# Perceiver layer with quantised context product, self-attention and routed low-rank experts

A Trainium2 kernel in raw Bass, and a series of changes to it. Each change is traced through the code, then its result is given.

The kernel normalises and quantises `x`, multiplies it by eight quantised context chunks, and then runs layer norm, self-attention, an output projection and a base layer with routed LoRA experts. Sync loads each context or weight chunk as four pieces into `raw`, Scalar scales the context or rounds weights into `w_hi`, and Vector writes the quantised context or the remainder `w_lo`. Tensor multiplies each piece into PSUM banks, and Scalar and Vector read the banks out while the next piece is prepared. Counting semaphores order every hand-over: `ctx_in`, `ctx_scaled`, `ctx_rounded`, `ctx_quantised` and `ctx_used` for the context, and `weights_in`, `w_hi_ready`, `w_ready` and `w_used` for the weights.

## The inputs

The reference program's inputs, by name, type and shape:

~~~text
x: float32 [2, 128, 2048]
ctx_4096: float32 [2, 2048, 2048]
L0_xattn_x1_scale: float32 [1]
L0_xattn_x1_zp: float32 [1]
L0_xattn_x2_scale: float32 [1]
L0_xattn_x2_zp: float32 [1]
L0_attn_attn_qkvw: float32 [2048, 6144]
L0_attn_attn_qkvb: float32 [6144]
L0_attn_attn_ow: float32 [2048, 2048]
L0_attn_attn_ob: float32 [2048]
L0_ffn_W_base: float32 [2048, 2048]
L0_ffn_b_base: float32 [2048]
L0_ffn_W_router: float32 [8, 2048]
L0_ffn_A: float32 [8, 16, 2048]
L0_ffn_B: float32 [8, 2048, 16]
~~~

## The kernel

This version passes the check below. Parts that the changes do not touch are left out, as marked.

~~~python
import concourse.bass as bass
from concourse import mybir
from contextlib import ExitStack
B, T, D = 2, 128, 2048
P = 128
HEADS, HD = 32, 64
EXPERTS, RANK = 8, 16
LORA_SCALING = 32.0 / RANK
EPS = 1e-5
KT = D // P
COLS = 512
CH = D // COLS
PIECES = 4
KP = KT // PIECES
PIECE = KP * COLS
GROUPS = 4
TILES = 4
AW = EXPERTS * RANK + EXPERTS
SCALE = HD ** -0.5
ROUND = 1.5 * 2.0 ** 23
QMAX, QMID = 255.0, 128.0
CTX_PIECES = B * CH * PIECES
OW0, BASE0, LORA = 12, 16, 17
WEIGHT_CHUNKS = 21
def perceiver_layer(nc, x_in, ctx_pieces, quant_in, qkv_pieces, qk_bias_in, v_bias_in, ow_pieces, ob_in,
                    base_pieces, base_bias_in, aw_pieces, expert_b_in, out):
    fp32, f32r, bf16, u32 = mybir.dt.float32, mybir.dt.float32r, mybir.dt.bfloat16, mybir.dt.uint32
    ALU = mybir.AluOpType
    ACT = mybir.ActivationFunctionType
    AX = mybir.AxisListType
    ctx = ExitStack()
    with ctx:
        def sb(name, shape, dt=fp32):
            return ctx.enter_context(nc.sbuf_tensor(name, shape, dt))
        def sem(name):
            return ctx.enter_context(nc.semaphore(name))
        x = sb("x", [P, B, D])
        xT_hi = sb("xT_hi", [P, KT, B * T], f32r)
        xT_lo = sb("xT_lo", [P, KT, B * T], f32r)
        attT_hi = sb("attT_hi", [P, KT, B * T], f32r)
        attT_lo = sb("attT_lo", [P, KT, B * T], f32r)
        raw = sb("raw", [P, PIECES, PIECE])
        w_hi = sb("w_hi", [P, PIECES, PIECE], f32r)
        w_lo = sb("w_lo", [P, PIECES, PIECE], f32r)
        group = sb("group", [P, 3, 1024])
        qT = group[:, 0, :].rearrange("p (t n) -> p t n", t=TILES)
        kT = group[:, 1, :].rearrange("p (t n) -> p t n", t=TILES)
        v = group[:, 2, :].rearrange("p (b n) -> p b n", b=B)
        xn = group[:, 0:2, :].rearrange("p a n -> p (a n)")
        xq = group[:, 2, :].bitcast(bf16)
        soft = sb("soft", [P, 4, COLS])
        probs = soft[:, 0:2, :]
        probsT = soft[:, 2:4, :]
        xqT = soft[:, :, :].rearrange("p a n -> p (a n)").bitcast(bf16).rearrange(
            "p (b k t) -> p b k t", b=B, k=KT)
        h_part = soft[:, 0, :]
        h = soft[:, 1, :]
        hwT = soft[:, 2, 0:B * T].rearrange("p (b t) -> p b t", b=B)
        rows = sb("rows", [P, 2, D])
        ctx_q = rows[:, :, :].rearrange("p a n -> p (a n)").bitcast(bf16).rearrange(
            "p (s n) -> p s n", s=PIECES)
        expert_b = rows[:, 1, :]
        col_term = sb("col_term", [P, COLS])
        ident = sb("ident", [P, P])
# ... lines 65 to 67 left out
        quant = sb("quant", [P, 4])
        inv_s1, inv_s2, off1, off2, s12, col_scale, off12 = (sb(n, [P, 1]) for n in (
            "inv_s1", "inv_s2", "off1", "off2", "s12", "col_scale", "off12"))
        row_term = sb("row_term", [P, B])
        row_sum = sb("row_sum", [P, B])
# ... lines 73 to 80 left out
            "top_prob", "route_exp", "route_prob", "one_hot", "combine"))
        top_id = sb("top_id", [P, B, EXPERTS], u32)
        top_idf = sb("top_idf", [P, B, EXPERTS])
        route_max, route_sum, route_inv, top2_sum, top2_inv = (sb(n, [P, B]) for n in (
            "route_max", "route_sum", "route_inv", "top2_sum", "top2_inv"))
        top2_weight = sb("top2_weight", [P, B, 2])
        ps = ctx.enter_context(nc.psum_tensor("ps", [P, 8, COLS], fp32))
        SET_A, SET_B = 0, 2
        SCORES, PROBST, ATT = 4, 6, 7
        x_in_done = [sem(f"x_in_done{b}") for b in range(B)]
        quant_in_done = sem("quant_in_done")
        qk_bias_done = sem("qk_bias_done")
        ctx_in = [sem(f"ctx_in{j}") for j in range(PIECES)]
        weights_in = [sem(f"weights_in{j}") for j in range(PIECES)]
        row_in = [sem(f"row_in{i}") for i in range(2)]
        constants = sem("constants")
        ident_zero = sem("ident_zero")
        setup = sem("setup")
        quant_ready = sem("quant_ready")
        root_arg, root_done = sem("root_arg"), sem("root_done")
        xq_affine = sem("xq_affine")
        xq_scaled = sem("xq_scaled")
        xq_ready = sem("xq_ready")
        xq_summed = sem("xq_summed")
        xq_turned = sem("xq_turned")
        xqT_ready = sem("xqT_ready")
        ctx_scaled = sem("ctx_scaled")
        ctx_rounded = sem("ctx_rounded")
        ctx_quantised = sem("ctx_quantised")
        ctx_used = sem("ctx_used")
        col_ready = sem("col_ready")
# ... lines 112 to 122 left out
        qk_stored = sem("qk_stored")
        v_stored = sem("v_stored")
        scored = sem("scored")
        max_ready, neg_max_ready = sem("max_ready"), sem("neg_max_ready")
# ... lines 127 to 137 left out
        h_part_ready = sem("h_part_ready")
        h_ready = sem("h_ready")
        route_exps = sem("route_exps")
        route_arg = sem("route_arg")
        route = sem("route")
        hw_ready = sem("hw_ready")
        hw_turned = sem("hw_turned")
        hwT_ready = sem("hwT_ready")
        out_summed = sem("out_summed")
        out_ready = sem("out_ready")
        stored = sem("stored")
        block = ctx.enter_context(nc.Block())
        def columns(n):
            return bass.ds(n * COLS, COLS)
        @block.sync
        def _(sp):
            sp.dma_start(quant[:, :], quant_in.partition_broadcast(P)).then_inc(quant_in_done, 16)
            sp.dma_start(x[:, 0, :], x_in[0, :, :]).then_inc(x_in_done[0], 16)
            def ctx_piece(c, j, first=False):
                if not first:
                    sp.wait_ge(ctx_quantised, (c - 1) * PIECES + j + 1)
                sp.dma_start(raw[:, j, :], ctx_pieces[c, j, :, :]).then_inc(ctx_in[j], 16)
            for j in range(PIECES):
                ctx_piece(0, j, first=True)
            sp.dma_start(x[:, 1, :], x_in[1, :, :]).then_inc(x_in_done[1], 16)
            sp.dma_start(qk_bias[:, :], qk_bias_in).then_inc(qk_bias_done, 16)
            with sp.Fori(1, B * CH) as c:
                for j in range(PIECES):
                    ctx_piece(c, j)
            def weight_piece(source, c, w, j):
                sp.wait_ge(w_ready, (w - 1) * PIECES + j + 1)
                width = source.shape[-1]
                sp.dma_start(raw[:, j, 0:width], source[c, j, :, :]).then_inc(weights_in[j], 16)
            for j in range(PIECES):
                sp.wait_ge(ctx_quantised, CTX_PIECES - PIECES + j + 1)
                sp.dma_start(raw[:, j, :], qkv_pieces[0, j, :, :]).then_inc(weights_in[j], 16)
            with sp.Fori(1, OW0) as c:
                for j in range(PIECES):
                    weight_piece(qkv_pieces, c, c, j)
            with sp.Fori(0, CH) as c:
                for j in range(PIECES):
                    weight_piece(ow_pieces, c, c + OW0, j)
            for j in range(PIECES):
                weight_piece(base_pieces, 0, BASE0, j)
            for j in range(PIECES):
                weight_piece(aw_pieces, 0, LORA, j)
            with sp.Fori(1, CH) as c:
                for j in range(PIECES):
                    weight_piece(base_pieces, c, c + LORA, j)
            for c in range(CH):
                for b in range(B):
                    sp.wait_ge(out_ready, 2 * c + b + 1)
                    sp.dma_start(out[b, :, c * COLS:(c + 1) * COLS], x[:, b, c * COLS:(c + 1) * COLS])\
                      .then_inc(stored, 16)
            sp.wait_ge(stored, 16 * CH * B)
        @block.gpsimd
        def _(pool):
            pool.memset(ident_bf[:, :], 0.0).then_inc(ident_zero, 1)
            pool.memset(ident[:, :], 0.0).then_inc(ident_zero, 1)
            pool.memset(ones_bf[:, :], 1.0).then_inc(constants, 1)
            for e in range(EXPERTS):
                ins = pool.memset(expert_ids[:, e:e + 1], float(e))
            ins.then_inc(constants, 1)
            pool.wait_ge(ident_zero, 2)
            for m in (ident_bf, ident):
                pool.affine_select(out=m[:, :], in_=m[:, :], compare_op=ALU.not_equal, fill=1.0, base=0,
                                   pattern=[[-1, P]], channel_multiplier=1).then_inc(constants, 1)
            pool.wait_ge(ctx_used, CTX_PIECES)
            pool.dma_start(rows[:, 0, :], v_bias_in.partition_broadcast(P)).then_inc(row_in[0], 16)
            pool.dma_start(rows[:, 1, :], ob_in.partition_broadcast(P)).then_inc(row_in[1], 16)
            pool.wait_ge(row_in[1], 16)
            for b in range(B):
                pool.wait_ge(normalised, b + 1)
                pool.tensor_tensor(x[:, b, :], x[:, b, :], rows[:, 1, :], ALU.add).then_inc(bias_added, 1)
            pool.wait_ge(bias_added, B)
            pool.dma_start(expert_b, expert_b_in).then_inc(row_in[1], 16)
            pool.wait_ge(v_stored, GROUPS)
            pool.dma_start(rows[:, 0, :], base_bias_in.partition_broadcast(P)).then_inc(row_in[0], 16)
            pool.wait_ge(row_in[0], 32)
            for b in range(B):
                pool.wait_ge(normalised, B + b + 1)
                pool.tensor_tensor(x[:, b, :], x[:, b, :], rows[:, 0, :], ALU.add).then_inc(bias_added, 1)
        @block.scalar
        def _(act):
            def ln_root(k, b):
                act.wait_ge(root_arg, k)
                act.activation(root[:, b:b + 1], var_eps[:, b:b + 1], ACT.Sqrt).then_inc(root_done, 1)
            def xq_scale_shift(b):
                act.wait_ge(xq_affine, b + 1)
                if b:
                    act.wait_ge(xq_summed, b)
                act.activation(xn, x[:, b, :], ACT.Identity, scale=xq_scale[:, b:b + 1],
                               bias=xq_bias[:, b:b + 1]).then_inc(xq_scaled, 1)
            def xq_sums(b):
                act.wait_ge(xq_ready, b + 1)
                act.activation(xn, xq, ACT.Copy, accum_out=row_sum[:, b:b + 1]).then_inc(xq_summed, 1)
            def xq_copies(b):
                for i in range(2):
                    act.wait_ge(xq_turned, 2 * b + i + 1)
                    act.activation(xqT[:, b, 8 * i:8 * i + 8, :].rearrange("p k t -> p (k t)"),
                                   ps[:, 4 + 2 * b + i, :].bitcast(bf16), ACT.Copy).then_inc(xqT_ready, 1)
            def ctx_scale(c, j):
                act.wait_ge(ctx_in[j], 16 * (c + 1))
                act.activation(raw[:, j, :], raw[:, j, :], ACT.Identity, scale=inv_s2[:, 0:1],
                               bias=quant[:, 3:4]).then_inc(ctx_scaled, 1)
            def ctx_columns(b, n):
                c = b * CH + n
                act.wait_ge(ctx_used, PIECES * (c + 1))
                if not (b == 0 and isinstance(n, int) and n == 0):
                    act.wait_ge(x1_sum, c)
                act.activation(col_term[:, :], ps[:, bass.ds(2 * n + 1, 1), :].rearrange("p a n -> p (a n)"),
                               ACT.Identity, scale=col_scale[:, 0:1],
                               bias=row_term[:, b:b + 1]).then_inc(col_ready, 1)
            def xT_round(k, b):
                for i in range(4):
                    act.wait_ge(xn_turned, k + i + 1)
                    act.activation(xT_hi[:, 4 * i:4 * i + 4, b * T:(b + 1) * T],
                                   ps[:, 4 + i, :].rearrange("p (k t) -> p k t", k=4), ACT.Copy)\
                       .then_inc(xT_hi_ready, 1)
            def ctx_chunk(b, n):
                ctx_scale(b * CH + n, 0)
                ctx_scale(b * CH + n, 1)
                ctx_columns(b, n - 1)
                ctx_scale(b * CH + n, 2)
                ctx_scale(b * CH + n, 3)
# ... lines 263 to 267 left out
                ctx_scale(0, j)
            xq_sums(0)
            ln_root(2, 1)
            ctx_scale(1, 0)
            ctx_scale(1, 1)
            xq_scale_shift(1)
            act.wait_ge(quant_ready, 2)
            ctx_columns(0, 0)
            ctx_scale(1, 2)
            ctx_scale(1, 3)
            xq_sums(1)
            xq_copies(1)
            with act.Fori(2, CH) as n:
                ctx_chunk(0, n)
            act.wait_ge(quant_ready, 3)
            ctx_scale(CH, 0)
            ctx_scale(CH, 1)
            ctx_columns(0, CH - 1)
            ctx_scale(CH, 2)
            ctx_scale(CH, 3)
            ln_root(3, 0)
            ctx_chunk(1, 1)
            xT_round(0, 0)
            with act.Fori(2, CH) as n:
                ctx_chunk(1, n)
            def split(w, j, used=None, width=PIECE):
                act.wait_ge(weights_in[j], 16 * (w + 1))
                if used is not None:
                    act.wait_ge(w_used, used)
                if width == PIECE:
                    dst, src = w_hi[:, j, :], raw[:, j, :]
                else:
                    dst = w_hi[:, j, 0:2 * width].rearrange("p (k c) -> p k c", k=KP)[:, :, 0:AW]
                    src = raw[:, j, 0:width].rearrange("p (k c) -> p k c", k=KP)
                act.activation(dst, src, ACT.Copy).then_inc(w_hi_ready, 1)
            def split_next(w, j):
                split(w + 1, j, PIECES * w + j + 1)
            def store_qk(which, g, w, guard=None):
                act.wait_ge(w_used, PIECES * (w + 1))
                if guard is not None:
                    act.wait_ge(*guard)
                dst, first = (qT, SET_A) if which == 0 else (kT, SET_B)
                for t in range(TILES):
                    ins = act.activation(dst[:, t, :], ps[:, first + t // 2, 256 * (t % 2):256 * (t % 2) + 256],
                                         ACT.Identity, bias=qk_bias[:, bass.ds(which * KT + g * TILES + t, 1)])
                ins.then_inc(qk_stored, 1)
            def exps(g, q):
                act.wait_ge(neg_max_ready, 4 * g + q + 1)
                if q >= 2:
                    act.wait_ge(probs_turned, 4 * g + q - 1)
                for t in range(TILES):
                    ins = act.activation(probs[:, q % 2, t * T:(t + 1) * T],
                                         ps[:, SCORES + q % 2, t * T:(t + 1) * T], ACT.Exp, scale=SCALE,
                                         bias=neg_max[:, q, t:t + 1], accum_out=exp_sum[:, q, t:t + 1])
                ins.then_inc(exp_ready, 1)
            def copy_probsT(g, q):
                act.wait_ge(probs_turned, 4 * g + q + 1)
                if q >= 2:
                    act.wait_ge(att_done, 2 * g + 1)
                act.activation(probsT[:, q % 2, :], ps[:, PROBST, :], ACT.Copy).then_inc(probsT_ready, 1)
            def att_round(g, b):
                act.wait_ge(att_done, 2 * g + b + 1)
                act.activation(attT_hi[:, bass.ds(g * TILES, TILES), b * T:(b + 1) * T],
                               ps[:, ATT, :].rearrange("p (t n) -> p t n", t=TILES), ACT.Copy)\
                   .then_inc(att_hi_ready, 1)
            split(0, 0)
            ctx_columns(1, CH - 1)
            split(0, 1)
            ln_root(4, 1)
            split(0, 2)
            split(0, 3)
            xT_round(4, 1)
            act.wait_ge(qk_bias_done, 16)
            for j in range(PIECES):
                split_next(0, j)
            for j in range(PIECES - 1):
                split_next(1, j)
            store_qk(0, 0, 1, (xn_turned, 8))
# ... lines 346 to 350 left out
            def attention_1(g, w):
                exps(g, 0)
                exps(g, 1)
                split_next(w, 0)
                copy_probsT(g, 0)
                exps(g, 2)
                split_next(w, 1)
                copy_probsT(g, 1)
                exps(g, 3)
                split_next(w, 2)
                att_round(g, 0)
                copy_probsT(g, 2)
            with act.Fori(1, GROUPS) as g:
                wq = 3 * g
                attention_1(g - 1, wq)
# ... lines 366 to 408 left out
        def _(dve):
            steps = [0]
            def step(ins):
                steps[0] += 1
                ins.then_inc(setup, 1)
                dve.wait_ge(setup, steps[0])
            def ln_start(k, b):
                step(dve.bn_aggr(mean_var[:, b, :], stats[:, b, :, :].rearrange("p c s -> p (c s)")))
                dve.tensor_scalar(var_eps[:, b:b + 1], mean_var[:, b, 1:2], EPS, None, ALU.add)\
                   .then_inc(root_arg, 1)
            def ln_finish(k, b):
                dve.wait_ge(root_done, k)
                s = slice(b, b + 1)
                step(dve.reciprocal(inv_root[:, s], root[:, s]))
                step(dve.tensor_scalar(better[:, s], var_eps[:, s], inv_root[:, s], root[:, s], ALU.mult, ALU.add))
                step(dve.tensor_scalar(better[:, s], better[:, s], 0.5, None, ALU.mult))
                step(dve.reciprocal(rstd[:, s], better[:, s]))
            def normalise(b):
                dve.tensor_scalar(xn, x[:, b, :], mean_var[:, b, 0:1], rstd[:, b:b + 1], ALU.subtract, ALU.mult)\
                   .then_inc(normalised, 1)
            def quant_terms():
                dve.wait_ge(quant_in_done, 16)
                dve.reciprocal(inv_s1[:, :], quant[:, 0:1])
                dve.tensor_scalar(off1[:, :], quant[:, 1:2], -1.0, QMID, ALU.mult, ALU.add)
                dve.tensor_scalar(off2[:, :], quant[:, 3:4], -1.0, QMID, ALU.mult, ALU.add)
                step(dve.tensor_tensor(s12[:, :], quant[:, 0:1], quant[:, 2:3], ALU.mult))
                step(dve.tensor_tensor(off12[:, :], s12[:, :], off2[:, :], ALU.mult))
                dve.tensor_tensor(col_scale[:, :], s12[:, :], off1[:, :], ALU.mult)
                dve.reciprocal(inv_s2[:, :], quant[:, 2:3]).then_inc(quant_ready, 1)
            def to_integers(dst, a):
                return dve.tensor_scalar(dst, a, ROUND, ROUND + QMID, ALU.add, ALU.subtract)
            def cut(a):
                return dve.tensor_scalar(a, a, -QMID, QMAX - QMID, ALU.max, ALU.min)
            def ln1_start(b):
                dve.wait_ge(x_in_done[b], 16)
                for n in range(CH):
                    ins = dve.bn_stats(stats[:, b, n, :], x[:, b, n * COLS:(n + 1) * COLS])
                step(ins)
                ln_start(b + 1, b)
            def ln1_affine(b):
                ln_finish(b + 1, b)
                s = slice(b, b + 1)
                step(dve.tensor_scalar(xq_scale[:, s], rstd[:, s], inv_s1[:, 0:1], None, ALU.mult))
                step(dve.tensor_scalar(xq_bias[:, s], xq_scale[:, s], mean_var[:, b, 0:1], -1.0, ALU.mult, ALU.mult))
                dve.tensor_scalar(xq_bias[:, s], xq_bias[:, s], quant[:, 1:2], None, ALU.add).then_inc(xq_affine, 1)
            def ln1_quantise(b):
                dve.wait_ge(xq_scaled, b + 1)
                if b:
                    dve.wait_ge(xq_turned, 2)
                step(to_integers(xq, xn))
                cut(xq).then_inc(xq_ready, 1)
            quant_terms()
            ln1_start(0)
            ln1_affine(0)
            ln1_quantise(0)
            def ctx_round(c, j, first):
                dve.wait_ge(ctx_scaled, PIECES * c + j + 1)
                if not first:
                    dve.wait_ge(ctx_used, PIECES * (c - 1) + j + 1)
                to_integers(ctx_q[:, j, :], raw[:, j, :]).then_inc(ctx_rounded, 1)
            def ctx_cut(c, j):
                dve.wait_ge(ctx_rounded, PIECES * c + j + 1)
                cut(ctx_q[:, j, :]).then_inc(ctx_quantised, 1)
            def ctx_pair(c, j, first=False):
                ctx_round(c, j, first)
                ctx_round(c, j + 1, first)
                ctx_cut(c, j)
                ctx_cut(c, j + 1)
            def x1_update(b, n):
                c = b * CH + n
                dve.wait_ge(col_ready, c + 1)
                dve.scalar_tensor_tensor(out=col_term[:, :],
                                         in0=ps[:, bass.ds(2 * n, 1), :].rearrange("p a n -> p (a n)"),
                                         scalar=s12[:, 0:1], in1=col_term[:, :], op0=ALU.mult, op1=ALU.add)\
                   .then_inc(x1_sum, 1)
                dve.wait_ge(x1_sum, c + 1)
                dve.tensor_tensor(x[:, b, columns(n)], x[:, b, columns(n)], col_term[:, :], ALU.add)\
                   .then_inc(x1_ready, 1)
                dve.wait_ge(x1_ready, c + 1)
                dve.bn_stats(stats[:, b, bass.ds(n, 1), :].rearrange("p a s -> p (a s)"), x[:, b, columns(n)])\
                   .then_inc(x1_stats, 1)
            def row_terms(b):
                dve.wait_ge(xq_summed, b + 1)
                step(dve.tensor_scalar(row_term[:, b:b + 1], off1[:, :], float(D), row_sum[:, b:b + 1],
                                       ALU.mult, ALU.add))
                dve.tensor_scalar(row_term[:, b:b + 1], row_term[:, b:b + 1], off12[:, 0:1], None,
                                  ALU.mult).then_inc(quant_ready, 1)
            def ctx_chunk(b, n):
                ctx_pair(b * CH + n, 0)
                x1_update(b, n - 1)
                ctx_pair(b * CH + n, 2)
            ctx_pair(0, 0, first=True)
            ctx_pair(0, 2, first=True)
            row_terms(0)
            ln1_start(1)
            ctx_pair(1, 0)
            ln1_affine(1)
            x1_update(0, 0)
            ctx_pair(1, 2)
            ln1_quantise(1)
            row_terms(1)
            with dve.Fori(2, CH) as n:
                ctx_chunk(0, n)
            ctx_pair(CH, 0)
            x1_update(0, CH - 1)
            dve.wait_ge(x1_stats, CH)
            ln_start(3, 0)
            ctx_pair(CH, 2)
            ln_finish(3, 0)
            dve.wait_ge(xq_turned, 2 * B)
            normalise(0)
            def xT_rest(k, b):
                for i in range(4):
                    dve.wait_ge(xT_hi_ready, k + i + 1)
                    part = xT_hi[:, 4 * i:4 * i + 4, b * T:(b + 1) * T].bitcast(fp32)
                    dve.tensor_tensor(xT_lo[:, 4 * i:4 * i + 4, b * T:(b + 1) * T],
                                      ps[:, 4 + i, :].rearrange("p (k t) -> p k t", k=4), part,
                                      ALU.subtract).then_inc(xT_ready, 1)
            ctx_chunk(1, 1)
            xT_rest(0, 0)
            with dve.Fori(2, CH) as n:
                ctx_chunk(1, n)
            def split(w, j, width=PIECE):
                dve.wait_ge(w_hi_ready, PIECES * w + j + 1)
                if width == PIECE:
                    dst, src, hi = w_lo[:, j, :], raw[:, j, :], w_hi[:, j, :].bitcast(fp32)
                else:
                    both = w_hi[:, j, 0:2 * width].rearrange("p (k c) -> p k c", k=KP)
                    dst, hi = both[:, :, AW:2 * AW], both[:, :, 0:AW].bitcast(fp32)
                    src = raw[:, j, 0:width].rearrange("p (k c) -> p k c", k=KP)
                dve.tensor_tensor(dst, src, hi, ALU.subtract).then_inc(w_ready, 1)
            split(0, 0)
            x1_update(1, CH - 1)
            dve.wait_ge(x1_stats, 2 * CH)
            ln_start(4, 1)
            split(0, 1)
            ln_finish(4, 1)
            dve.wait_ge(xn_turned, 4)
            normalise(1)
            split(0, 2)
            split(0, 3)
            xT_rest(4, 1)
            def store_v(g, w, bank):
                dve.wait_ge(w_used, PIECES * (w + 1))
                for b in range(B):
                    ins = dve.tensor_tensor(v[:, b, :], ps[:, bank + b, :], rows[:, 0, columns(g)], ALU.add)
                ins.then_inc(v_stored, 1)
            dve.wait_ge(row_in[0], 16)
            for j in range(PIECES - 1):
                split(1, j)
            store_v(0, 0, SET_B)
            split(1, 3)
            for j in range(PIECES):
                split(2, j)
            for j in range(PIECES):
                split(3, j)
            def maxima(g, q):
                dve.wait_ge(scored, 4 * g + q + 1)
                dve.tensor_reduce(row_max[:, q, :], ps[:, SCORES + q % 2, :].rearrange("p (t n) -> p t n", t=TILES),
                                  AX.X, ALU.max).then_inc(max_ready, 1)
                dve.wait_ge(max_ready, 4 * g + q + 1)
                dve.tensor_scalar(neg_max[:, q, :], row_max[:, q, :], -SCALE, None, ALU.mult)\
                   .then_inc(neg_max_ready, 1)
            def divide_by_sums(g, q):
                dve.wait_ge(exp_ready, 4 * g + q + 1)
                dve.reciprocal(inv_sum[:, q, :], exp_sum[:, q, :]).then_inc(inv_sum_ready, 1)
                dve.wait_ge(inv_sum_ready, 4 * g + q + 1)
                for t in range(TILES):
                    part = probs[:, q % 2, t * T:(t + 1) * T]
                    ins = dve.tensor_scalar(part, part, inv_sum[:, q, t:t + 1], None, ALU.mult)
                ins.then_inc(probs_ready, 1)
            def att_rest(g, b):
                dve.wait_ge(att_hi_ready, 2 * g + b + 1)
                dve.tensor_tensor(attT_lo[:, bass.ds(g * TILES, TILES), b * T:(b + 1) * T],
                                  ps[:, ATT, :].rearrange("p (t n) -> p t n", t=TILES),
                                  attT_hi[:, bass.ds(g * TILES, TILES), b * T:(b + 1) * T].bitcast(fp32),
                                  ALU.subtract).then_inc(att_ready, 1)
            def attention_1(g, w):
# ... lines 587 to 610 left out
            updates = [0]
            def x2_update(w, c, b, bank, used=None):
                dve.wait_ge(w_used, PIECES * (w + 1) if used is None else used)
                xc = x[:, b, c * COLS:(c + 1) * COLS]
                dve.tensor_tensor(xc, xc, ps[:, bank, :], ALU.add).then_inc(x2_ready, 1)
                updates[0] += 1
                dve.wait_ge(x2_ready, updates[0])
                dve.bn_stats(stats[:, b, c, :], xc).then_inc(x2_stats, 1)
# ... lines 619 to 630 left out
                split(OW0 + 3, j)
            for b in range(B):
                x2_update(OW0 + 2, 2, b, SET_B + b)
            split(OW0 + 3, 3)
            dve.wait_ge(m0_done, 1)
            x2_update(OW0 + 3, 3, 0, SET_A, used=PIECES * (OW0 + 3))
            dve.wait_ge(x2_stats, 2 * CH - 1)
            ln_start(5, 0)
            ln_finish(5, 0)
            normalise(0)
            split(BASE0, 0)
            split(BASE0, 1)
            split(BASE0, 2)
            xT_rest(8, 0)
            x2_update(OW0 + 3, 3, 1, SET_A + 1)
            dve.wait_ge(x2_stats, 2 * CH)
            ln_start(6, 1)
            split(BASE0, 3)
            ln_finish(6, 1)
            dve.wait_ge(xn_turned, 12)
            normalise(1)
            xT_rest(12, 1)
            for j in range(PIECES):
                split(LORA, j, width=KP * AW)
            for j in range(PIECES):
                split(LORA + 1, j)
            for b in range(B):
                dve.wait_ge(h_part_ready, b + 1)
                dve.tensor_tensor(h[:, b * AW:(b + 1) * AW], ps[:, 4 + b, 0:AW], h_part[:, b * AW:(b + 1) * AW],
                                  ALU.add).then_inc(h_ready, 1)
            dve.wait_ge(h_ready, B)
            for b in range(B):
# ... lines 663 to 666 left out
            for b in range(B):
# ... lines 668 to 673 left out
                dve.tensor_copy(top_idf[:, b, :], top_id[:, b, :])
                step(dve.tensor_tensor(top2_sum[:, s], top_prob[:, b, 0:1], top_prob[:, b, 1:2], ALU.add))
                step(dve.reciprocal(top2_inv[:, s], top2_sum[:, s]))
                step(dve.tensor_scalar(top2_weight[:, b, :], top_prob[:, b, 0:2], top2_inv[:, s], LORA_SCALING,
# ... lines 678 to 680 left out
                step(dve.tensor_scalar(combine[:, b, :], expert_ids[:, :], top_idf[:, b, 0:1],
                                       top2_weight[:, b, 0:1], ALU.is_equal, ALU.mult))
                step(dve.tensor_tensor(combine[:, b, :], combine[:, b, :], one_hot[:, b, :], ALU.add))
                for e in range(EXPERTS):
                    part = h[:, b * AW + e * RANK:b * AW + (e + 1) * RANK]
                    ins = dve.tensor_scalar(part, part, combine[:, b, e:e + 1], None, ALU.mult)
                ins.then_inc(hw_ready, 1)
            for j in range(PIECES - 1):
                split(LORA + 2, j)
            dve.wait_ge(hw_turned, 1)
            dve.tensor_copy(hwT, ps[:, 6, 0:B * T].rearrange("p (b t) -> p b t", b=B)).then_inc(hwT_ready, 1)
            split(LORA + 2, 3)
            def out_update(c, bank):
                dve.wait_ge(out_summed, c + 1)
                for b in range(B):
                    xc = x[:, b, c * COLS:(c + 1) * COLS]
                    dve.tensor_tensor(xc, xc, ps[:, bank + b, :], ALU.add).then_inc(out_ready, 1)
            dve.wait_ge(bias_added, 2 * B)
            out_update(0, SET_B)
# ... lines 700 to 705 left out
        def _(pe):
            def ctx_chunk(b, n):
                c = b * CH + n
                for j in range(PIECES):
                    pe.wait_ge(ctx_quantised, PIECES * c + j + 1)
                    for k in range(KP):
                        kt = j * KP + k
                        moving = ctx_q[:, j, k * COLS:(k + 1) * COLS]
                        for lhsT, bank in ((xqT[:, b, kt, :], 2 * n), (ones_bf[:, :], 2 * n + 1)):
                            ins = pe.matmul(ps[:, bass.ds(bank, 1), :].rearrange("p a n -> p (a n)"), lhsT, moving,
                                            start=kt == 0, stop=kt == KT - 1)
                    ins.then_inc(ctx_used, 1)
            def turn_xn(k, b):
                pe.wait_ge(normalised, k // 4 + 1)
                for i in range(4):
                    if k:
                        pe.wait_ge(xT_ready, k - 4 + i + 1)
                    for t in range(4):
                        kt = 4 * i + t
                        ins = pe.transpose(ps[:, 4 + i, t * P:(t + 1) * P], xn[:, kt * P:(kt + 1) * P], ident[:, :])
                    ins.then_inc(xn_turned, 1)
            def turn_xq(b):
                pe.wait_ge(xq_ready, b + 1)
                for i in range(2):
                    for t in range(8):
                        kt = 8 * i + t
                        ins = pe.transpose(ps[:, 4 + 2 * b + i, :].bitcast(bf16)[:, t * P:(t + 1) * P],
                                           xq[:, kt * P:(kt + 1) * P], ident_bf[:, :])
                    ins.then_inc(xq_turned, 1)
# ... lines 735 to 750 left out
            with pe.Fori(2, CH) as n:
                ctx_chunk(1, n)
            def tokens_piece(lhs_hi, lhs_lo, j, first_bank, batches, closes=True):
                for b in batches:
                    tok = slice(b * T, (b + 1) * T)
                    for k in range(KP):
                        kt = j * KP + k
                        cols = slice(k * COLS, (k + 1) * COLS)
                        for n, (a, w) in enumerate(((lhs_hi, w_hi), (lhs_hi, w_lo), (lhs_lo, w_hi))):
                            ins = pe.matmul(ps[:, first_bank + b, :], a[:, kt, tok], w[:, j, cols],
                                            start=kt == 0 and n == 0,
                                            stop=closes and kt == KT - 1 and n == 2)
                return ins
            def piece_ready(w, j):
                pe.wait_ge(w_ready, PIECES * w + j + 1)
            def tokens_chunk(lhs_hi, lhs_lo, w, bank):
                for j in range(PIECES):
                    piece_ready(w, j)
                    tokens_piece(lhs_hi, lhs_lo, j, bank, range(B)).then_inc(w_used, 1)
            def features_piece(w, j, bank):
                piece_ready(w, j)
                for k in range(KP):
                    kt = j * KP + k
                    for t in range(TILES):
                        cols = slice(k * COLS + t * P, k * COLS + (t + 1) * P)
                        for n, (wp, a) in enumerate(((w_hi, xT_hi), (w_lo, xT_hi), (w_hi, xT_lo))):
                            ins = pe.matmul(ps[:, bank + t // 2, 256 * (t % 2):256 * (t % 2) + 256],
                                            wp[:, j, cols], a[:, kt, :], start=kt == 0 and n == 0 and t % 2 == 0,
                                            stop=kt == KT - 1 and n == 2, skip_group_check=True)
                ins.then_inc(w_used, 1)
# ... lines 781 to 789 left out
            for j in range(PIECES):
                features_piece(1, j, SET_A)
            pe.wait_ge(v_stored, 1)
            for j in range(PIECES):
                features_piece(2, j, SET_B)
            def scores(g, q):
                if q >= 2:
                    pe.wait_ge(exp_ready, 4 * g + q - 1)
                r, tok = slice(HD * (q % 2), HD * (q % 2) + HD), slice((q // 2) * T, (q // 2 + 1) * T)
                for t in range(TILES):
                    ins = pe.matmul(ps[:, SCORES + q % 2, t * T:(t + 1) * T], qT[r, t, tok], kT[r, t, tok],
                                    start=True, stop=True)
                ins.then_inc(scored, 1)
            def turn_probs(g, q):
                pe.wait_ge(probs_ready, 4 * g + q + 1)
                if q:
                    pe.wait_ge(probsT_ready, 4 * g + q)
                for t in range(TILES):
                    ins = pe.transpose(ps[:, PROBST, t * T:(t + 1) * T], probs[:, q % 2, t * T:(t + 1) * T],
                                       ident[:, :])
                ins.then_inc(probs_turned, 1)
            def attend(g, b):
                pe.wait_ge(probsT_ready, 4 * g + 2 * b + 2)
                pe.wait_ge(v_stored, g + 1)
                if b:
                    pe.wait_ge(att_ready, 2 * g + b)
                for t in range(TILES):
                    for odd in range(2):
                        head = 2 * t + odd
                        ins = pe.matmul(ps[HD * odd:HD * (odd + 1), ATT, t * T:(t + 1) * T],
                                        v[:, b, head * HD:(head + 1) * HD], probsT[:, odd, t * T:(t + 1) * T],
                                        start=True, stop=True)
                ins.then_inc(att_done, 1)
            with pe.Fori(1, GROUPS) as g:
# ... lines 824 to 827 left out
                scores(last, 1)
                pe.wait_ge(v_stored, g)
                features_piece(wq, 0, SET_A)
                turn_probs(last, 0)
# ... lines 832 to 845 left out
                tokens_chunk(xT_hi, xT_lo, wq + 2, SET_A)
            def ow_piece(w, j, bank, batches=range(B)):
                piece_ready(w, j)
                return tokens_piece(attT_hi, attT_lo, j, bank, batches)
# ... lines 850 to 891 left out
            for j in range(PIECES):
                tokens_piece(xT_hi, xT_lo, j, SET_B, (1,), closes=False).then_inc(w_used, 1)
            for j in range(PIECES):
                piece_ready(LORA, j)
# ... lines 896 to 902 left out
                ins.then_inc(w_used, 1)
            def base_chunk(c, bank):
                for j in range(PIECES):
                    piece_ready(LORA + c, j)
                    tokens_piece(xT_hi, xT_lo, j, bank, range(B), closes=False).then_inc(w_used, 1)
            def add_lora(c, bank):
                for b in range(B):
                    ins = pe.matmul(ps[:, bank + b, :], hwT[:, b, :], expert_b[:, c * COLS:(c + 1) * COLS],
                                    start=False, stop=True)
                ins.then_inc(out_summed, 1)
# ... lines 913 to 928 left out
def _in_pieces(w, chunks):
    n = w.shape[1] // chunks
    return w.reshape(PIECES, KP, P, chunks, n).transpose(3, 0, 2, 1, 4).reshape(chunks, PIECES, P, KP * n)
def kernel(x, ctx_4096, L0_xattn_x1_scale, L0_xattn_x1_zp, L0_xattn_x2_scale, L0_xattn_x2_zp, L0_attn_attn_qkvw,
# ... lines 933 to 959 left out
    args = [nc.dram_tensor(n, t.shape, mybir.dt.from_np(t.dtype), kind="ExternalInput").ap()
            for n, t in arrays.items()]
    out = nc.dram_tensor("out", (B, T, D), mybir.dt.float32, kind="ExternalOutput").ap()
# ... lines 963 to 966 left out
~~~

## The check

Each version is built for the chip and then run in the instruction-level simulator with its race detector on. The run must end, and the outputs must be finite and agree with the reference within bounds. A version can fail by a data race (a PSUM bank conflict among them), a semaphore race, a deadlock, NaN or inf, wrong values, a read of memory that it has not written, or a refusal by the build. The simulator fills memory that was never written with NaN and refuses most reads of bytes that still belong to an earlier tile.

## Change 1, to the kernel above

~~~diff
--- before.py
+++ after.py
@@ -20,6 +20,7 @@
 ROUND = 1.5 * 2.0 ** 23
 QMAX, QMID = 255.0, 128.0
 CTX_PIECES = B * CH * PIECES
+CTX_SLOTS = 2 * PIECES
 OW0, BASE0, LORA = 12, 16, 17
 WEIGHT_CHUNKS = 21
 def perceiver_layer(nc, x_in, ctx_pieces, quant_in, qkv_pieces, qk_bias_in, v_bias_in, ow_pieces, ob_in,
@@ -40,6 +41,8 @@
         attT_hi = sb("attT_hi", [P, KT, B * T], f32r)
         attT_lo = sb("attT_lo", [P, KT, B * T], f32r)
         raw = sb("raw", [P, PIECES, PIECE])
+        with nc.sbuf_tensor("ctx_raw", [P, CTX_SLOTS, PIECE], fp32) as ctx_raw:
+            pass
         w_hi = sb("w_hi", [P, PIECES, PIECE], f32r)
         w_lo = sb("w_lo", [P, PIECES, PIECE], f32r)
         group = sb("group", [P, 3, 1024])
@@ -147,21 +150,27 @@
         out_ready = sem("out_ready")
         stored = sem("stored")
         block = ctx.enter_context(nc.Block())
+        def ctx_slot(c, j):
+            if isinstance(c, int):
+                return ctx_raw[:, c % 2 * PIECES + j, :]
+            return ctx_raw[:, bass.ds(c % 2 * PIECES + j, 1), :].rearrange("p a n -> p (a n)")
         def columns(n):
             return bass.ds(n * COLS, COLS)
         @block.sync
         def _(sp):
             sp.dma_start(quant[:, :], quant_in.partition_broadcast(P)).then_inc(quant_in_done, 16)
             sp.dma_start(x[:, 0, :], x_in[0, :, :]).then_inc(x_in_done[0], 16)
-            def ctx_piece(c, j, first=False):
-                if not first:
-                    sp.wait_ge(ctx_quantised, (c - 1) * PIECES + j + 1)
-                sp.dma_start(raw[:, j, :], ctx_pieces[c, j, :, :]).then_inc(ctx_in[j], 16)
-            for j in range(PIECES):
-                ctx_piece(0, j, first=True)
+            def ctx_piece(c, j):
+                if not isinstance(c, int):
+                    sp.wait_ge(ctx_rounded, (c - 2) * PIECES + j + 1)
+                sp.dma_start(ctx_slot(c, j), ctx_pieces[c, j, :, :]).then_inc(ctx_in[j], 16)
+            for j in range(PIECES):
+                ctx_piece(0, j)
             sp.dma_start(x[:, 1, :], x_in[1, :, :]).then_inc(x_in_done[1], 16)
+            for j in range(PIECES):
+                ctx_piece(1, j)
             sp.dma_start(qk_bias[:, :], qk_bias_in).then_inc(qk_bias_done, 16)
-            with sp.Fori(1, B * CH) as c:
+            with sp.Fori(2, B * CH) as c:
                 for j in range(PIECES):
                     ctx_piece(c, j)
             def weight_piece(source, c, w, j):
@@ -169,7 +178,6 @@
                 width = source.shape[-1]
                 sp.dma_start(raw[:, j, 0:width], source[c, j, :, :]).then_inc(weights_in[j], 16)
             for j in range(PIECES):
-                sp.wait_ge(ctx_quantised, CTX_PIECES - PIECES + j + 1)
                 sp.dma_start(raw[:, j, :], qkv_pieces[0, j, :, :]).then_inc(weights_in[j], 16)
             with sp.Fori(1, OW0) as c:
                 for j in range(PIECES):
@@ -238,7 +246,7 @@
                                    ps[:, 4 + 2 * b + i, :].bitcast(bf16), ACT.Copy).then_inc(xqT_ready, 1)
             def ctx_scale(c, j):
                 act.wait_ge(ctx_in[j], 16 * (c + 1))
-                act.activation(raw[:, j, :], raw[:, j, :], ACT.Identity, scale=inv_s2[:, 0:1],
+                act.activation(ctx_slot(c, j), ctx_slot(c, j), ACT.Identity, scale=inv_s2[:, 0:1],
                                bias=quant[:, 3:4]).then_inc(ctx_scaled, 1)
             def ctx_columns(b, n):
                 c = b * CH + n
@@ -330,6 +338,7 @@
                 act.activation(attT_hi[:, bass.ds(g * TILES, TILES), b * T:(b + 1) * T],
                                ps[:, ATT, :].rearrange("p (t n) -> p t n", t=TILES), ACT.Copy)\
                    .then_inc(att_hi_ready, 1)
+            act.wait_ge(ctx_rounded, CTX_PIECES - PIECES)
             split(0, 0)
             ctx_columns(1, CH - 1)
             split(0, 1)
@@ -465,7 +474,7 @@
                 dve.wait_ge(ctx_scaled, PIECES * c + j + 1)
                 if not first:
                     dve.wait_ge(ctx_used, PIECES * (c - 1) + j + 1)
-                to_integers(ctx_q[:, j, :], raw[:, j, :]).then_inc(ctx_rounded, 1)
+                to_integers(ctx_q[:, j, :], ctx_slot(c, j)).then_inc(ctx_rounded, 1)
             def ctx_cut(c, j):
                 dve.wait_ge(ctx_rounded, PIECES * c + j + 1)
                 cut(ctx_q[:, j, :]).then_inc(ctx_quantised, 1)
~~~

The context pieces now load into `ctx_raw`, eight slots on the bytes later given to `w_hi` and `w_lo`, with `ctx_slot` alternating halves by chunk. Two things are to be checked: whether `ctx_in[j]` at `16 * (c + 1)` proves that chunk `c`'s piece has landed when chunk `c + 1`'s may be in flight, and whether all use of `ctx_raw` ends before `w_hi` and `w_lo` are written.

`sp` issues `ctx_piece(0, j)` for four pieces, then the load of `x[:, 1, :]`, then `ctx_piece(1, j)`. Both calls pass an integer, so `if not isinstance(c, int):` skips the only wait. The loads go to different slots, 0–3 and 4–7, yet both add 16 to the same `ctx_in[j]`.

`ctx_scale(0, j)` waits for 16. The Trainium skill's page "DMA: Bandwidth & Descriptors" states that a transfer's 16 arrives in parts from engines that finish independently, and that two transfers in flight on one semaphore can fill each other's count. Sixteen on `ctx_in[0]` can thus include parts of chunk 1 while part of chunk 0 is missing. The wait does not prove that chunk 0 landed; a chip could scale stale bytes.

The second place holds. Slots 0–3 lie on `w_hi` and 4–7 on `w_lo`. Scalar's wait for `ctx_rounded` at 28 covers chunk 6, the last even chunk, before `w_hi` is written. Vector's `ctx_cut(7, 3)` waits for 32 before its `split(0, 0)` writes `w_lo`. The shared `ctx_in[j]` is the semaphore race.

Verdict: it fails with a semaphore race.

Result: the version failed with a semaphore race.

~~~text
SemaphoreRace: Activation (I-351) waits for semaphore $104 ctx_in0 >= 16, which can be met by SP (I-54) (incremented it to 16) and also by SP (I-59) (incremented it to 32): on hardware the wait may pass after either.
~~~

## Change 2, to the kernel above

~~~diff
--- before.py
+++ after.py
@@ -541,7 +541,6 @@
             x1_update(1, CH - 1)
             dve.wait_ge(x1_stats, 2 * CH)
             ln_start(4, 1)
-            split(0, 1)
             ln_finish(4, 1)
             dve.wait_ge(xn_turned, 4)
             normalise(1)
@@ -551,8 +550,8 @@
             def store_v(g, w, bank):
                 dve.wait_ge(w_used, PIECES * (w + 1))
                 for b in range(B):
-                    ins = dve.tensor_tensor(v[:, b, :], ps[:, bank + b, :], rows[:, 0, columns(g)], ALU.add)
-                ins.then_inc(v_stored, 1)
+                    dve.tensor_tensor(v[:, b, :], ps[:, bank + b, :], rows[:, 0, columns(g)], ALU.add)\
+                       .then_inc(v_stored, 1)
             dve.wait_ge(row_in[0], 16)
             for j in range(PIECES - 1):
                 split(1, j)
@@ -640,8 +639,8 @@
             normalise(0)
             split(BASE0, 0)
             split(BASE0, 1)
+            xT_rest(8, 0)
             split(BASE0, 2)
-            xT_rest(8, 0)
             x2_update(OW0 + 3, 3, 1, SET_A + 1)
             dve.wait_ge(x2_stats, 2 * CH)
             ln_start(6, 1)
~~~

The Vector engine's `split(0, 1)` call is taken out, `store_v` increments `v_stored` once per batch, and `xT_rest(8, 0)` moves ahead of `split(BASE0, 2)`. Two things are to be checked: whether each awaited value of `v_stored` still means that both batches of `v` are stored, and whether `w_lo[:, 1, :]` is written for chunk 0 and `w_ready` reaches every count awaited.

`store_v` now adds 1 to `v_stored` for each of two batches, so group 0 takes it to 2. `pool.wait_ge(v_stored, GROUPS)` awaits 4, which the second group now supplies, so the load of `base_bias_in` may overwrite `rows[:, 0, :]` while Vector still reads it for later groups. This is a fault, but `store_v(0, 0, SET_B)` first waits for `w_used` at 4, so chunk 0's products come earlier.

For chunk 0 Vector now runs `split(0, 0)`, `split(0, 2)` and `split(0, 3)`. The second of these takes `w_ready` to 2, which satisfies `piece_ready(0, 1)`. `tokens_piece` with `j` = 1 then reads `w_lo` at piece 1.

Vector's next write of that slice is `split(1, 1)`, which waits for `w_hi_ready` at 6. Scalar's `split_next(0, 1)` supplies the sixth only after `w_used` reaches 2, so after the product with piece 1. Tensor therefore reads `w_lo[:, 1, :]` before anything is written there. The count is also one short: `piece_ready(0, 3)` awaits 4, which only `split(1, 0)` supplies.

Verdict: it reads memory that it has not written, or goes out of bounds.

Result: the version read memory that it had not written, or went out of bounds.

~~~text
RuntimeError: Attempt to read data for sbuf tensor w_lo (id: 13) accessed memory that's uninitialized
~~~

## Change 3, to the kernel above

~~~diff
--- before.py
+++ after.py
@@ -20,6 +20,7 @@
 ROUND = 1.5 * 2.0 ** 23
 QMAX, QMID = 255.0, 128.0
 CTX_PIECES = B * CH * PIECES
+CTX_SLOTS = 2 * PIECES
 OW0, BASE0, LORA = 12, 16, 17
 WEIGHT_CHUNKS = 21
 def perceiver_layer(nc, x_in, ctx_pieces, quant_in, qkv_pieces, qk_bias_in, v_bias_in, ow_pieces, ob_in,
@@ -40,6 +41,8 @@
         attT_hi = sb("attT_hi", [P, KT, B * T], f32r)
         attT_lo = sb("attT_lo", [P, KT, B * T], f32r)
         raw = sb("raw", [P, PIECES, PIECE])
+        with nc.sbuf_tensor("ctx_raw", [P, CTX_SLOTS, PIECE], fp32) as ctx_raw:
+            pass
         w_hi = sb("w_hi", [P, PIECES, PIECE], f32r)
         w_lo = sb("w_lo", [P, PIECES, PIECE], f32r)
         group = sb("group", [P, 3, 1024])
@@ -90,7 +93,7 @@
         x_in_done = [sem(f"x_in_done{b}") for b in range(B)]
         quant_in_done = sem("quant_in_done")
         qk_bias_done = sem("qk_bias_done")
-        ctx_in = [sem(f"ctx_in{j}") for j in range(PIECES)]
+        ctx_in = [sem(f"ctx_in{s}") for s in range(CTX_SLOTS)]
         weights_in = [sem(f"weights_in{j}") for j in range(PIECES)]
         row_in = [sem(f"row_in{i}") for i in range(2)]
         constants = sem("constants")
@@ -147,29 +150,31 @@
         out_ready = sem("out_ready")
         stored = sem("stored")
         block = ctx.enter_context(nc.Block())
+        def ctx_slot(c, j):
+            return c % 2 * PIECES + j
         def columns(n):
             return bass.ds(n * COLS, COLS)
         @block.sync
         def _(sp):
             sp.dma_start(quant[:, :], quant_in.partition_broadcast(P)).then_inc(quant_in_done, 16)
             sp.dma_start(x[:, 0, :], x_in[0, :, :]).then_inc(x_in_done[0], 16)
-            def ctx_piece(c, j, first=False):
-                if not first:
-                    sp.wait_ge(ctx_quantised, (c - 1) * PIECES + j + 1)
-                sp.dma_start(raw[:, j, :], ctx_pieces[c, j, :, :]).then_inc(ctx_in[j], 16)
-            for j in range(PIECES):
-                ctx_piece(0, j, first=True)
+            def ctx_piece(c, slot):
+                sp.dma_start(ctx_raw[:, slot, :], ctx_pieces[c, slot % PIECES, :, :]).then_inc(ctx_in[slot], 16)
+            for slot in range(PIECES):
+                ctx_piece(0, slot)
             sp.dma_start(x[:, 1, :], x_in[1, :, :]).then_inc(x_in_done[1], 16)
+            for slot in range(PIECES, CTX_SLOTS):
+                ctx_piece(1, slot)
             sp.dma_start(qk_bias[:, :], qk_bias_in).then_inc(qk_bias_done, 16)
-            with sp.Fori(1, B * CH) as c:
-                for j in range(PIECES):
-                    ctx_piece(c, j)
+            with sp.Fori(1, B * CH // 2) as pair:
+                for slot in range(CTX_SLOTS):
+                    sp.wait_ge(ctx_rounded, (pair - 1) * CTX_SLOTS + slot + 1)
+                    ctx_piece(2 * pair + slot // PIECES, slot)
             def weight_piece(source, c, w, j):
                 sp.wait_ge(w_ready, (w - 1) * PIECES + j + 1)
                 width = source.shape[-1]
                 sp.dma_start(raw[:, j, 0:width], source[c, j, :, :]).then_inc(weights_in[j], 16)
             for j in range(PIECES):
-                sp.wait_ge(ctx_quantised, CTX_PIECES - PIECES + j + 1)
                 sp.dma_start(raw[:, j, :], qkv_pieces[0, j, :, :]).then_inc(weights_in[j], 16)
             with sp.Fori(1, OW0) as c:
                 for j in range(PIECES):
@@ -237,8 +242,9 @@
                     act.activation(xqT[:, b, 8 * i:8 * i + 8, :].rearrange("p k t -> p (k t)"),
                                    ps[:, 4 + 2 * b + i, :].bitcast(bf16), ACT.Copy).then_inc(xqT_ready, 1)
             def ctx_scale(c, j):
-                act.wait_ge(ctx_in[j], 16 * (c + 1))
-                act.activation(raw[:, j, :], raw[:, j, :], ACT.Identity, scale=inv_s2[:, 0:1],
+                part = ctx_raw[:, ctx_slot(c, j), :]
+                act.wait_ge(ctx_in[ctx_slot(c, j)], 16 * (c // 2 + 1))
+                act.activation(part, part, ACT.Identity, scale=inv_s2[:, 0:1],
                                bias=quant[:, 3:4]).then_inc(ctx_scaled, 1)
             def ctx_columns(b, n):
                 c = b * CH + n
@@ -277,7 +283,7 @@
             ctx_scale(1, 3)
             xq_sums(1)
             xq_copies(1)
-            with act.Fori(2, CH) as n:
+            for n in range(2, CH):
                 ctx_chunk(0, n)
             act.wait_ge(quant_ready, 3)
             ctx_scale(CH, 0)
@@ -288,7 +294,7 @@
             ln_root(3, 0)
             ctx_chunk(1, 1)
             xT_round(0, 0)
-            with act.Fori(2, CH) as n:
+            for n in range(2, CH):
                 ctx_chunk(1, n)
             def split(w, j, used=None, width=PIECE):
                 act.wait_ge(weights_in[j], 16 * (w + 1))
@@ -330,6 +336,7 @@
                 act.activation(attT_hi[:, bass.ds(g * TILES, TILES), b * T:(b + 1) * T],
                                ps[:, ATT, :].rearrange("p (t n) -> p t n", t=TILES), ACT.Copy)\
                    .then_inc(att_hi_ready, 1)
+            act.wait_ge(ctx_rounded, CTX_PIECES - PIECES)
             split(0, 0)
             ctx_columns(1, CH - 1)
             split(0, 1)
@@ -465,7 +472,7 @@
                 dve.wait_ge(ctx_scaled, PIECES * c + j + 1)
                 if not first:
                     dve.wait_ge(ctx_used, PIECES * (c - 1) + j + 1)
-                to_integers(ctx_q[:, j, :], raw[:, j, :]).then_inc(ctx_rounded, 1)
+                to_integers(ctx_q[:, j, :], ctx_raw[:, ctx_slot(c, j), :]).then_inc(ctx_rounded, 1)
             def ctx_cut(c, j):
                 dve.wait_ge(ctx_rounded, PIECES * c + j + 1)
                 cut(ctx_q[:, j, :]).then_inc(ctx_quantised, 1)
~~~

Context pieces load into eight `ctx_raw` slots on the later bytes of `w_hi` and `w_lo`, with one `ctx_in` semaphore per slot, paired-chunk loads and unrolled Scalar loops. Two things are to be checked: whether all use of `ctx_raw` ends before `w_hi` and `w_lo` are written, and whether `ctx_slot(c, j)` selects the loaded slot when `c` comes from the Vector engine's `Fori`.

`ctx_raw` has eight pieces of 8192 bytes per partition and `w_hi` has four, so slots 0–3 lie on `w_hi` and 4–7 on `w_lo`. Even chunks use 0–3. `act.wait_ge(ctx_rounded, CTX_PIECES - PIECES)` waits for 28, every piece of chunks 0 to 6, before Scalar's `split(0, 0)` writes `w_hi`. Odd chunks use 4–7, and `ctx_cut(7, 3)` waits for 32 before Vector reaches its own `split(0, 0)`, which writes `w_lo`. Each rounding followed `ctx_scaled`, and each scaling followed its load, so loads and in-place scaling have ended too.

In Vector's loops `c` is 2, 3, 6 and 7, and `c % 2 * PIECES + j` gives `j` or `4 + j`. `sp` puts chunk `2 * pair + slot // PIECES` into those same slots. The list `ctx_in` is indexed only by integers, since Scalar's loops are unrolled. It awaits 16 to 64 per slot, 16 for each load. A reload waits for `(pair - 1) * CTX_SLOTS + slot + 1` roundings, the slot's previous chunk, so one load per semaphore is in flight.

Verdict: it passes the check.

Result: the version passed the check.
